# A change to a kernel

A Trainium2 kernel in raw Bass. Each change is traced through the code before it is run; then its result is given, and at the end why.

## The inputs

The reference program's inputs, by name, type and shape:

~~~text
L0_attn_x: float32 [1, 2048, 256]
L0_attn_q_a_w: float32 [682, 256]
L0_attn_q_a_ln: float32 [682]
L0_attn_q_b_w: float32 [2048, 682]
L0_attn_kv_a_w: float32 [96, 256]
L0_attn_kv_a_ln: float32 [32]
L0_attn_kv_b_w: float32 [3072, 32]
L0_attn_o_w: float32 [256, 2048]
L0_ffn_gate_w: float32 [256, 32]
L0_ffn_w_gate: float32 [32, 256, 176]
L0_ffn_w_up: float32 [32, 256, 176]
L0_ffn_w_down: float32 [32, 176, 256]
L0_ffn_sw_gate: float32 [256, 352]
L0_ffn_sw_up: float32 [256, 352]
L0_ffn_sw_down: float32 [352, 256]
L0_c: float32 [1, 256]
L0_wmod: float32 [256, 1536]
~~~

## The kernel

This version passes the check below. Parts that the changes do not touch are left out, as marked.

~~~python
from contextlib import ExitStack
import numpy as np
import concourse.bass as bass
from concourse import mybir
F32 = mybir.dt.float32
F32R = mybir.dt.float32r
F16 = mybir.dt.float16
I32 = mybir.dt.int32
U32 = mybir.dt.uint32
ALU = mybir.AluOpType
ACT = mybir.ActivationFunctionType
AX = mybir.AxisListType
ds = bass.ds
P = 128
S = 2048
D = 256
T = S // P
DK = D // P
H = 16
ROPE = 64
HALF = ROPE // 2
C = 32
QK = 128
V = 128
KA = ROPE + C
KS = KA + 1
QR = 682
RT = -(-QR // P)
RL = QR - (RT - 1) * P
HC = H * C
QC = 512
E = 32
TOPK = 6
GROUPS = 4
EPG = E // GROUPS
M = 176
MH = M // 2
RW = D + 1 + TOPK
WIN = DK * 2 * M
WOUT = 2 * D
SLOT_TILES = S * TOPK // P + E
STEPS_V = 4 * 4 + 2
MX = 2 * T
SCALE = float(1.0 / np.sqrt(np.float32(QK)))
STEPS = 32
P_SCALE = 2.0 ** 14
C_SCALE = 16.0
CP = 64
NB = 8
class Chain:
    def __init__(self, engine, semaphore):
        self.engine, self.semaphore, self.before, self.now = engine, semaphore, 0, 0
# ... lines 53 to 58 left out
        self.before, self.now = self.start + i * each, 0
    def leave(self, end, unit=1):
        assert self.now == self.each * unit, (self.now, self.each, unit)
        self.before, self.now = self.start + end * self.each, 0
def program(nc, a, out):
    top = ExitStack()
    with top:
        def sb(stack, name, cols, dt=F32, parts=P):
            return stack.enter_context(nc.sbuf_tensor(name, [parts, cols], dt))
        x = sb(top, "x", T * D)
        ident = sb(top, "ident", P)
        ones = sb(top, "ones", P)
        mod = sb(top, "mod", 6 * D)
        wov = sb(top, "wov", 4 * D)
        cbar = sb(top, "cbar", T * HC)
        slots_dram = nc.dram_tensor("expert_rows", [E * S + 4 * P, RW], F32, kind="Internal").ap()
        ranked_dram = nc.dram_tensor("ranked_out", [SLOT_TILES * P + TOPK * S, D], F32, kind="Internal").ap()
        att = ExitStack()
        with att:
            hT = sb(att, "hT", DK * S)
            weff = sb(att, "weff", DK * H * KA)
            c_hi = sb(att, "c_hi", T * CP, F16)
            c_lo = sb(att, "c_lo", T * CP, F16)
            cosq = sb(att, "cosq", S)
            sinq = sb(att, "sinq", S)
            k_hi = sb(att, "k_hi", S, F32R)
            k_lo = sb(att, "k_lo", S, F32R)
            mods_and_weights(nc, a, x, ident, ones, mod, wov, hT, weff, c_hi, c_lo, cosq, sinq, k_hi, k_lo, cbar)
            attention(nc, hT, weff, c_hi, c_lo, cosq, sinq, k_hi, k_lo, ident, slots_dram, cbar)
        ffn(nc, a, x, ident, mod, wov, cbar, slots_dram, ranked_dram, out)
def mods_and_weights(nc, a, x, ident, ones, mod, wov, hT, weff, c_hi, c_lo, cosq, sinq, k_hi, k_lo, cbar):
    st = ExitStack()
    with st:
        def sb(name, cols, dt=F32):
            return st.enter_context(nc.sbuf_tensor(name, [P, cols], dt))
        def pb(name, banks=1):
            return st.enter_context(nc.psum_tensor(name, [P, 512 * banks], F32))
        def sem(name):
            return st.enter_context(nc.semaphore(name))
# ... lines 98 to 116 left out
        rstd = sb("rstd", T)
# ... lines 118 to 141 left out
        var_ready = sem("var_ready")
# ... lines 143 to 165 left out
        block = st.enter_context(nc.Block())
        NLW = 9
# ... lines 168 to 198 left out
        def _(gp):
            step = Chain(gp, pool)
            step(gp.memset(ident[:, :], 0.0))
            step(gp.affine_select(out=ident[:, :], in_=ident[:, :], compare_op=ALU.not_equal, fill=1.0,
                                  base=0, pattern=[[-1, P]], channel_multiplier=1))
            step(gp.memset(ones[:, :], 1.0))
            step(gp.memset(k_hi[KA:KS, :].bitcast(F32), 1.0))
            step(gp.memset(k_lo[KA:KS, :].bitcast(F32), 0.0))
            step(gp.memset(fold[:, :], 0.0))
            step(gp.memset(caug[:, :], 0.0))
            step(gp.memset(caug[:, :].rearrange("p (t n) -> p t n", t=T)[:, :, C:C + 1], 1.0))
            step(gp.tensor_copy(fold[0:ROPE, :].rearrange("p (h n) -> p h n", h=H)[:, :, 0:ROPE],
                                ident[0:ROPE, 0:ROPE].rearrange("p (h n) -> p h n", h=1).to_broadcast([ROPE, H, ROPE])))
            gp.sem_inc(consts, 4)
# ... lines 213 to 461 left out
                    last = pe.matmul(pk[g % 2][C * j:C * (j + 1), 0:D], wv[:, h * C:(h + 1) * C],
                                     woT[:, h * D:(h + 1) * D], start=True, stop=True)
                last.then_inc(ov_mm, 1)
def attention(nc, hT, weff, c_hi, c_lo, cosq, sinq, k_hi, k_lo, ident, slots_dram, cbar):
    st = ExitStack()
    with st:
        def sb(name, cols, dt=F32):
            return st.enter_context(nc.sbuf_tensor(name, [P, cols], dt))
        def pb(name, cols=QC):
            return st.enter_context(nc.psum_tensor(name, [P, cols], F32))
        def sem(name):
            return st.enter_context(nc.semaphore(name))
# ... lines 474 to 505 left out
        zeroed = sem("zeroed")
        vec = sem("vec")
        def plan(g, first=False, more=True, after=True):
# ... lines 509 to 525 left out
        block = st.enter_context(nc.Block())
        @block.sync
        def _(sp):
            rows = slots_dram.rearrange("(n p r) d -> n p (r d)", p=P, r=4)
            sp.wait_ge(zero_rows, 4)
            with sp.Fori(0, E * S // (4 * P) + 1) as n:
                sp.dma_start(rows[ds(n, 1), :, :].rearrange("a p n -> (a p) n"), zeros[:, :]).then_inc(zeroed, 16)
            sp.wait_ge(zeroed, 16 * (E * S // (4 * P) + 1))
        @block.gpsimd
        def _(gp):
            gp.memset(prob_scale[:, :], float(np.log(P_SCALE))).then_inc(zero_rows, 1)
            gp.wait_ge(zero_rows, 1)
            for u in range(2):
                gp.memset(q_lo[u][KA:KS, :].bitcast(F32), 0.0).then_inc(zero_rows, 1)
                gp.wait_ge(zero_rows, u + 2)
            gp.memset(zeros[:, :], 0.0).then_inc(zero_rows, 1)
            with gp.Fori(0, H) as h:
                for s in range(STEPS):
                    n = h * STEPS + s
                    gp.wait_ge(p_ready, n + 3)
                    gp.wait_ge(o_mm, n + 1)
                    gp.tensor_tensor(prob_lo[s % NB][:, :], prob[s % 2][:, :], prob_hi[s % NB][:, :],
                                     ALU.subtract).then_inc(lo_ready, 1)
        @block.scalar
        def _(act):
            w3 = weff[:, :].rearrange("p (k n) -> p k n", k=DK)
            def copy_wq(h):
                act.copy(wq[:, :].rearrange("p (k n) -> p k n", k=DK), w3[:, :, ds(h * KA, KA)]).then_inc(wq_ready, 1)
            def head(h, more=True):
                for s in range(STEPS):
                    n = h * STEPS + s
                    act.wait_ge(s_mm, n + 1)
                    act.wait_ge(lo_ready, n + 1)
                    act.wait_ge(o_mm, n + 1)
                    act.activation(prob[s % 2][:, :], p_s[s % 2][:, :], ACT.Exp, bias=prob_scale[:, :],
                                   scale=SCALE)
                    act.activation(prob_hi[s % NB][:, :], p_s[s % 2][:, :], ACT.Exp, bias=prob_scale[:, :],
                                   scale=SCALE).then_inc(p_ready, 1)
                    if s == 9 and more:
                        act.wait_ge(x_mm, x_use(2 * h, ("project", 1)) + 1)
                        copy_wq(h + 1)
            act.preload_act_table(ACT.Exp)
            copy_wq(0)
            with act.Fori(0, H - 1) as h:
                head(h)
            head(H - 1, more=False)
# ... lines 572 to 610 left out
            def half_head(h, half, first=False, more=True, after=True):
                m = 2 * h + half
                for g in range(4):
                    if g == 0 and not first:
                        copy_out(m - 1)
                    for todo in plan(g, first, more, after):
                        for what in todo:
                            kind, c = what
                            if kind == "max":
                                maximum(c, m + 1)
                            elif kind == "turn":
                                turn(1 - half, h - (1 - half), x_use(m, what) - (0 if more else 1))
                            elif kind == "row":
                                row(c, 1 - half, x_use(m, what))
                            elif c == 1:
                                project(m + 1, 1, 1 - half, x_use(m, what))
                            else:
                                project(m + 2, 0, half, x_use(m, what))
# ... lines 629 to 681 left out
            def scores(part, kt, m, half, rows_use):
                if part == 0:
                    if kt == 0:
                        pe.wait_ge(x_used, rows_use + 2)
                    pe.wait_ge(p_ready, 16 * m + kt + 1)
                keys = slice(kt * P, (kt + 1) * P)
                kk, qq = ((k_hi, q_hi), (k_hi, q_lo), (k_lo, q_hi))[part]
                for j in range(2):
                    last = pe.matmul(p_s[kt % 2][:, j * QC:(j + 1) * QC], kk[0:KS, keys],
                                     qq[half][0:KS, j * QC:(j + 1) * QC], start=(part == 0), stop=(part == 2))
                if part == 2:
                    last.then_inc(s_mm, 1)
# ... lines 694 to 704 left out
            def half_head(h, half, first=False, more=True, after=True):
                m = 2 * h + half
                for g in range(4):
                    at = plan(g, first, more, after)
                    for slot in range(12):
                        kt, part = 4 * g + 2 + slot // 3, slot % 3
                        if kt < 16:
                            scores(part, kt, m, half, None)
                        elif more:
                            scores(part, kt - 16, m + 1, 1 - half, x_use(m, ("row", 1)))
                        for what in at[slot]:
                            kind, c = what
                            if kind == "max":
                                maximum(c, m + 1, 1 - half)
                            elif kind == "turn":
                                turn(m - 1, x_use(m, what) - (0 if more else 1))
                            elif kind == "row":
                                row(c, m + 1, x_use(m, what))
                            elif c == 1:
                                project(1, h + half, 1 - half, x_use(m, what))
                            else:
                                project(0, h + 1, half, x_use(m, what))
                    for kt in range(4 * g, 4 * g + 4):
                        weigh(kt, m)
# ... lines 729 to 744 left out
            half_head(H - 1, 0, after=False)
            half_head(H - 1, 1, more=False, after=False)
            turn(2 * H - 1, 5 * 2 * H - 1)
def ffn(nc, a, x, ident, mod, wov, cbar, slots_dram, ranked_dram, out):
    outer = ExitStack()
    with outer:
        weight = outer.enter_context(nc.sbuf_tensor("weight", [P, T * 8], F32))
        mixture(nc, a, x, ident, mod, wov, cbar, weight, slots_dram, ranked_dram)
        combine(nc, x, weight, ranked_dram, out)
def mixture(nc, a, x, ident, mod, wov, cbar, weight, slots_dram, ranked_dram):
    st = ExitStack()
    with st:
        def sb(name, cols, dt=F32, parts=P):
            return st.enter_context(nc.sbuf_tensor(name, [parts, cols], dt))
        def pb(name):
            return st.enter_context(nc.psum_tensor(name, [P, 512], F32))
        def sem(name):
            return st.enter_context(nc.semaphore(name))
        U = 8
        UNITS = 2 * T
        PADG = 16
        PADE = E + 8
        GROUP = ((0, 2), (2, 8), (8, 16))
        gate = sb("gate", DK * E)
        lower = sb("lower", P)
        ones = sb("ones2", P)
        limits = sb("limits", E * T)
        numbers = sb("numbers", 1)
        tokens = sb("tokens", T)
        own = sb("own", SLOT_TILES)
        chosen_before = sb("chosen_before", (len(GROUP) + 1) * E)
        ws = [sb("ws0", WIN + WOUT), sb("ws1", WIN + WOUT)]
        ctb = [sb("ctb0", HC), sb("ctb1", HC)]
        stats = sb("stats2", T * 6)
        mv = sb("mv2", T * 2)
        rstd = sb("rstd2", T)
# ... lines 781 to 799 left out
        picked = sb("picked", E)
# ... lines 801 to 824 left out
        p_t = p_h = bank[4:6]
        p_l, p_pos = bank[6], bank[7]
        p_r = bank[6:8]
        ld = sem("ld3")
        ld_ws = sem("ld_ws3")
        pads = sem("pads3")
        pool = sem("pool3")
# ... lines 832 to 838 left out
        var_ready = sem("var_ready3")
        root_ready = sem("root_ready3")
# ... lines 841 to 844 left out
        sc_ready = sem("sc_ready3")
# ... lines 846 to 852 left out
        slots_ready = sem("slots_ready3")
# ... lines 854 to 873 left out
        issued = sem("issued")
        ranked = [sem(f"ranked{n}") for n in range(U)]
        block = st.enter_context(nc.Block())
        NLD = 9
        CREDIT = {r_mm: U, r_used: 2, g_mm: 2, hid_ready: 2, h_mm: 2, h_used: 2, y_mm: U, y_ready: 2}
        t3 = lambda z, n=E: z[:, :].rearrange("p (t n) -> p t n", n=n)
        @block.sync
        def _(sp):
            for s, n in CREDIT.items():
                sp.sem_inc(s, n)
            for k in range(DK):
                sp.dma_start(gate[:, k * E:(k + 1) * E], a["gate"][k * P:(k + 1) * P, :]).then_inc(ld, 16)
            sp.dma_start(tokens[:, :], a["tokens"]).then_inc(ld, 16)
            sp.dma_start(lower[:, :], a["lower"]).then_inc(ld, 16)
            sp.dma_start(chosen_before[:, 0:E], a["regions"]).then_inc(ld, 16)
            sp.dma_start(limits[:, :], a["limits"]).then_inc(ld, 16)
            sp.dma_start(numbers[:, :], a["numbers"]).then_inc(ld, 16)
            sp.dma_start(own[:, :], a["own"]).then_inc(ld, 32)
            for n in range(2):
                sp.dma_start(ws[n][:, :], a["experts"][E + n, :, :]).then_inc(ld_ws, 16)
            def load_weights(i, u):
                e = sp.value_load(tile_expert[0:1, ds(i + u, 1)], min_val=0, max_val=E - 1)
                sp.wait_ge(y_mm, i + u + 1)
                sp.dma_start(w[u][:, :], a["experts"][ds(e, 1), :, :].rearrange("a p n -> (a p) n")).then_inc(w_ld[u], 16)
            def load_rows(i, u, first=False):
                r = sp.value_load(tile_row[0:1, ds(i + u, 1)], min_val=0, max_val=E * S)
                if not first:
                    sp.wait_ge(y_ready, i + u - U + 3)
                sp.dma_start(rows[u][:, :], slots_dram[ds(r, P), :]).then_inc(row_ld[u], 16)
            sp.wait_ge(tables, 2)
            for u in range(U):
                load_weights(0, u)
            sp.wait_ge(scattered, 16 * TOPK * T)
            for u in range(U):
                load_rows(0, u, first=True)
            with sp.Fori(1, SLOT_TILES // U) as trip_no:
                i = trip_no * U
                for u in range(U):
                    load_weights(i, u)
                    load_rows(i, u)
        @block.gpsimd
        def _(gp):
# ... lines 916 to 920 left out
            step(gp.memset(ekey[:, :], 2.0))
            gp.memset(epad[:, :].rearrange("p (t n) -> p t n", t=T)[:, :, E:PADE], 2.0).then_inc(pads, 1)
            gp.wait_ge(pads, 1)
            gp.wait_ge(ld, 16 * NLD)
            gp.tensor_copy(t3(hall, RW)[:, :, D], tokens[:, :]).then_inc(pads, 1)
            gp.wait_ge(pads, 2)
            gp.wait_ge(ld_ws, 32)
# ... lines 928 to 949 left out
        def _(act):
            def copy_turned(t):
                act.wait_ge(ct_mm, t + 1)
                if t >= 2:
                    act.wait_ge(att_mm, t - 1)
                act.copy(ctb[t % 2][:, :], p_ct[t % 2][:, :]).then_inc(ct_ready, 1)
# ... lines 956 to 960 left out
            act.wait_ge(col_ready, 1)
            for t in range(2):
                copy_turned(t)
            for t in range(T + 1):
                if t < T:
                    act.wait_ge(var_ready, t + 1)
                    act.activation(rstd[:, t:t + 1], rstd[:, t:t + 1], ACT.Sqrt).then_inc(root_ready, 1)
                if t >= 1:
                    act.wait_ge(t_mm, t)
                    modulate(h2T[:, (t - 1) * D:t * D], p_t[(t - 1) % 2], t_ready)
                if t + 2 < T:
                    copy_turned(t + 2)
                for g, (first, last) in enumerate(GROUP):
                    if last == t:
                        cols = slice(first * E, last * E)
                        act.wait_ge(l_mm, last)
                        act.activation(sc[:, cols], p_l[:, cols], ACT.Exp, scale=-1.0).then_inc(sc_ready, 1)
# ... lines 978 to 994 left out
            def copy_rows(n, u):
                act.wait_ge(r_mm, n + U + 1)
                act.wait_ge(g_mm, n + 1)
                modulate(rT[u % 2], p_r[u % 2], r_used)
            def silu_gate(n, u):
                act.wait_ge(g_mm, n + 3)
                act.wait_ge(hid_ready, n + 1)
                act.activation(ex[u % 2][:, :], p_g[u % 2][:, 0:M], ACT.Silu).then_inc(silued, 1)
            def copy_hidden(n, u):
                act.wait_ge(h_mm, n + 3)
                act.wait_ge(y_mm, n + U - 1)
                act.copy(hidT[u % 2][:, :], p_h[u % 2][0:MH, 0:2 * P]).then_inc(h_used, 1)
            def trip(n, u, left=U):
                copy_hidden(n, u)
                if left >= 2:
                    silu_gate(n + 2, u + 2)
                if left >= 3:
                    copy_rows(n + 3, u + 3)
            copy_rows(0, 0)
            for n in range(2):
                silu_gate(n, n)
# ... lines 1016 to 1023 left out
        def _(v):
# ... lines 1025 to 1033 left out
            def normalize(t):
                xt = x[:, t * D:(t + 1) * D]
                v.wait_ge(root_ready, t + 1)
                step(v.reciprocal(rstd[:, t:t + 1], rstd[:, t:t + 1]))
                v.tensor_scalar(hall[:, t * RW:t * RW + D], xt, mv[:, t * 2:t * 2 + 1], rstd[:, t:t + 1],
                                ALU.subtract, ALU.mult).then_inc(h_ready, 1)
            by_group = lambda z, n: z.rearrange("p (t g n) -> p t g n", t=n, g=GROUPS)
            def choose(g):
                first, last = GROUP[g]
                n = last - first
                tiles = range(first, last)
                cols = slice(first * E, last * E)
                four = slice(first * GROUPS, last * GROUPS)
                wide = lambda z: z[:, four].rearrange("p (t g n) -> p t g n", t=n, n=1).to_broadcast([P, n, GROUPS, EPG])
                v.wait_ge(sc_ready, g + 1)
                step(v.tensor_scalar(sc[:, cols], sc[:, cols], 1.0, None, ALU.add))
                step(v.reciprocal(sc[:, cols], sc[:, cols]))
                step(v.tensor_reduce(t3(gpad, PADG)[:, first:last, 0:GROUPS], by_group(sc[:, cols], n), AX.X, ALU.max))
                for t in tiles:
                    done = v.max(gtop[:, t * 8:(t + 1) * 8], gpad[:, t * PADG:t * PADG + 8])
                step(done)
                step(v.tensor_copy(t3(gkey, 8)[:, first:last, 0:2], t3(gtop, 8)[:, first:last, 0:2]))
                for t in tiles:
                    done = v.match_replace(grep[:, t * PADG:(t + 1) * PADG], gkey[:, t * 8:(t + 1) * 8],
                                           gpad[:, t * PADG:(t + 1) * PADG], -5.0)
                step(done)
                step(v.tensor_scalar(t3(gmask, GROUPS)[:, first:last], t3(grep, PADG)[:, first:last, 0:GROUPS], -5.0, None,
                                     ALU.is_equal))
                step(v.tensor_scalar(gpen[:, four], gmask[:, four], -1.0, None, ALU.add))
                step(v.tensor_tensor(by_group(tmp[:, cols], n), by_group(sc[:, cols], n), wide(gmask), ALU.mult))
                inside = t3(epad, PADE)[:, first:last, 0:E].rearrange("p t (g n) -> p t g n", g=GROUPS)
                step(v.tensor_tensor(inside, by_group(tmp[:, cols], n), wide(gpen), ALU.add))
                for t in tiles:
                    done = v.max(etop[:, t * 8:(t + 1) * 8], epad[:, t * PADE:t * PADE + E])
                step(done)
                step(v.tensor_copy(t3(ekey, 8)[:, first:last, 0:TOPK], t3(etop, 8)[:, first:last, 0:TOPK]))
                for t in tiles:
                    done = v.match_replace(erep[:, t * PADE:(t + 1) * PADE], ekey[:, t * 8:(t + 1) * 8],
                                           epad[:, t * PADE:(t + 1) * PADE], -5.0)
                step(done)
                v.tensor_scalar(t3(chosen)[:, first:last], t3(erep, PADE)[:, first:last, 0:E], -5.0, None,
                                ALU.is_equal).then_inc(chosen_ready, 1)
                v.wait_ge(chosen_ready, g + 1)
                step(v.tensor_reduce(picked[:, :], chosen[:, cols].rearrange("p (t e) -> p e t", t=n), AX.X, ALU.add))
                v.tensor_tensor(chosen_before[:, (g + 1) * E:(g + 2) * E], chosen_before[:, g * E:(g + 1) * E], picked[:, :],
                                ALU.add).then_inc(before_ready, 1)
                v.wait_ge(before_ready, g + 1)
            def place(g):
                first, last = GROUP[g]
                cols = slice(first * E, last * E)
                v.wait_ge(pos_mm, g + 1)
                step(v.scalar_tensor_tensor(out=val[:, cols], in0=p_pos[:, cols], scalar=1.0, in1=chosen[:, cols],
                                            op0=ALU.add, op1=ALU.mult))
                for t in range(first, last):
                    done = v.max(vtop[:, t * 8:(t + 1) * 8], val[:, t * E:(t + 1) * E])
                step(done)
                top = t3(vtop, 8)[:, first:last, 0:TOPK]
                step(v.tensor_scalar(t3(hall, RW)[:, first:last, D + 1:RW], top, -1.0, None, ALU.add))
                v.tensor_scalar(t3(slot, 8)[:, first:last, 0:TOPK], top, -1.0, None, ALU.add).then_inc(slots_ready, 1)
# ... lines 1093 to 1121 left out
            def weigh_tokens(j):
                if j < 0:
                    step(v.tensor_tensor(wn[:, :], sc[:, :], chosen[:, :], ALU.mult))
                    step(v.tensor_reduce(wsum[:, :], t3(wn), AX.X, ALU.add))
                    step(v.reciprocal(wsum[:, :], wsum[:, :]))
                    step(v.tensor_tensor(t3(wn), t3(wn), wsum[:, :].rearrange("p (t n) -> p t n", n=1).to_broadcast([P, T, E]),
                                         ALU.mult))
                    return
                step(v.tensor_tensor(t3(pick), t3(val), t3(vtop, 8)[:, :, j:j + 1].to_broadcast([P, T, E]), ALU.is_equal))
                step(v.tensor_tensor(pick[:, :], pick[:, :], wn[:, :], ALU.mult))
                step(v.tensor_reduce(t3(weight, 8)[:, :, j], t3(pick), AX.X, ALU.add))
            v.wait_ge(col_mm, 1)
            v.tensor_copy(mcol[:, :], p_y[0][:, :].rearrange("p (n c) -> p n c", n=4)[:, :, 0]).then_inc(col_ready, 1)
            v.wait_ge(ld, 16 * NLD)
            v.wait_ge(pads, 1)
            for t in range(T + 1):
                if t < T:
                    token_tile(t)
                if t >= 1:
                    normalize(t - 1)
                for g in range(len(GROUP) - 1):
                    if t == GROUP[g][1] + 1:
                        choose(g)
                    if t == GROUP[g][1] + 2:
                        place(g)
            choose(len(GROUP) - 1)
            place(len(GROUP) - 1)
            def shared_hid(n):
                v.wait_ge(s_silued, n + 1)
                if n >= 2:
                    v.wait_ge(sh_mm, n - 1)
                v.tensor_tensor(hid[n % 2][:, :], ex[n % 2][:, :], p_g[n % 2][:, M:2 * M], ALU.mult).then_inc(s_hid, 1)
            for n in range(2):
                shared_hid(n)
            for n in range(UNITS):
                if n + 2 < UNITS:
                    shared_hid(n + 2)
                if n == 2:
                    tile_table()
                if n == 6:
                    keep_table()
                if n % 2 == 1:
                    t = n // 2
                    v.wait_ge(sd_mm, n + 1)
                    v.tensor_tensor(x[:, t * D:(t + 1) * D], p_y[t % 2][:, 0:D], x[:, t * D:(t + 1) * D],
                                    ALU.add).then_inc(s_added, 1)
                if n % 3 == 0 and n >= 9 and n // 3 - 4 < TOPK:
                    weigh_tokens(n // 3 - 4)
            def silu(n, u):
                up = p_g[u % 2][:, M:2 * M]
                v.wait_ge(silued, n + 1)
# ... lines 1173 to 1203 left out
        def _(pe):
            def turn_att(t):
                if t >= 2:
                    pe.wait_ge(ct_ready, t - 1)
                for g in range(4):
                    last = pe.transpose(p_ct[t % 2][:, g * P:(g + 1) * P],
                                        cbar[:, t * HC + g * P:t * HC + (g + 1) * P], ident[:, :])
                last.then_inc(ct_mm, 1)
# ... lines 1212 to 1226 left out
                last.then_inc(t_mm, 1)
            def logits(t):
                pe.wait_ge(t_ready, t + 1)
                for k in range(DK):
                    last = pe.matmul(p_l[:, t * E:(t + 1) * E], h2T[:, t * D + k * P:t * D + (k + 1) * P],
                                     gate[:, k * E:(k + 1) * E], start=(k == 0), stop=(k == DK - 1))
                last.then_inc(l_mm, 1)
            def positions(g):
                first, last = GROUP[g]
                n = last - first
                pe.wait_ge(chosen_ready, g + 1)
                if g:
                    pe.wait_ge(before_ready, g)
                wide = lambda z, m: z.rearrange("p (t e) -> p t e", t=1).to_broadcast([P, m, E])
                pe.matmul(p_pos[:, first * E:last * E], lower[:, :], chosen[:, first * E:last * E], start=True, stop=False,
                          skip_group_check=True)
                for i in range(n - 1):
                    pe.matmul(p_pos[:, (first + i + 1) * E:last * E].rearrange("p (t e) -> p t e", e=E), ones[:, :],
                              wide(chosen[:, (first + i) * E:(first + i + 1) * E], n - 1 - i), start=False, stop=False,
                              skip_group_check=True)
                pe.matmul(p_pos[:, first * E:last * E].rearrange("p (t e) -> p t e", e=E), ones[:, :],
                          wide(chosen_before[:, g * E:(g + 1) * E], n), start=False, stop=True,
                          skip_group_check=True).then_inc(pos_mm, 1)
            def count_chosen():
                pe.wait_ge(before_ready, len(GROUP))
                pe.wait_ge(sc_ready, len(GROUP))
                pe.matmul(p_l[:, 0:E], ones[:, :], chosen_before[:, len(GROUP) * E:(len(GROUP) + 1) * E], start=True,
                          stop=True).then_inc(cnt_mm, 1)
            def spread_table():
                pe.wait_ge(spread_ready, 1)
                pe.matmul(p_l[:, 0:2 * P], ones[:, :], spread[:, :], start=True, stop=True).then_inc(spread_mm, 1)
            for n, part in enumerate((4, 4, 3, 3)):
                c = part * D + n % 2 * P
                last = pe.transpose(p_y[0][:, n * P:(n + 1) * P], mod[:, c:c + P], ident[:, :])
            last.then_inc(col_mm, 1)
            pe.wait_ge(ld, 16 * NLD)
            pe.wait_ge(pads, 1)
            for t in range(2):
                turn_att(t)
            pe.wait_ge(col_ready, 1)
            for t in range(T + 1):
                if t < T:
                    project(t)
                if t >= 1:
                    turn_h(t - 1)
                if t + 2 < T:
                    turn_att(t + 2)
                if t >= 1:
                    logits(t - 1)
                for g in range(len(GROUP) - 1):
                    if t == GROUP[g][1] + 2:
                        positions(g)
            def shared_gate(n):
                t = n // 2
                if n >= 2:
                    pe.wait_ge(s_hid, n - 1)
                for k in range(DK):
                    last = pe.matmul(p_g[n % 2][:, 0:2 * M], h2T[:, t * D + k * P:t * D + (k + 1) * P],
                                     ws[n % 2][:, k * 2 * M:(k + 1) * 2 * M], start=(k == 0), stop=(k == DK - 1))
                last.then_inc(sg_mm, 1)
# ... lines 1287 to 1304 left out
            pe.wait_ge(folded, 2)
            for n in range(2):
                shared_gate(n)
            positions(len(GROUP) - 1)
            count_chosen()
            pe.wait_ge(x_used, T)
            for n in range(UNITS):
                shared_turn(n)
                if n + 2 < UNITS:
                    shared_gate(n + 2)
                shared_down(n)
                if n == 4:
                    spread_table()
            def turn_rows(n, u, ring):
                pe.wait_ge(row_ld[u % U], ring)
                pe.wait_ge(r_used, n + 1)
                for k in range(DK):
                    last = pe.transpose(p_r[u % 2][:, k * P:(k + 1) * P], rows[u % U][:, k * P:(k + 1) * P], ident[:, :])
                last.then_inc(r_mm, 1)
# ... lines 1324 to 1344 left out
            def trip(i, u, ring, left=U):
                n = i + u
                turn_hidden(n, u)
                if left >= 2:
                    gate_up(n + 2, u + 2, ring + (16 if u + 2 >= U else 0))
                if left >= 3:
                    turn_rows(n + 3, u + 3, ring + (16 if u + 3 >= U else 0))
                down(n, u)
            pe.wait_ge(tables, 2)
            pe.wait_ge(s_added, T)
# ... lines 1355 to 1364 left out
def combine(nc, x, weight, ranked_dram, out):
    st = ExitStack()
    with st:
        def sb(name, cols, dt=F32):
            return st.enter_context(nc.sbuf_tensor(name, [P, cols], dt))
        def sem(name):
            return st.enter_context(nc.semaphore(name))
        B = 8
        got = [sb(f"got{n}", TOPK * D) for n in range(B)]
        loaded = [sem(f"loaded{n}") for n in range(B)]
        done = sem("done5")
        written = sem("written5")
        vec = sem("vec5")
        block = st.enter_context(nc.Block())
        @block.sync
        def _(sp):
            ranks = ranked_dram[SLOT_TILES * P:SLOT_TILES * P + TOPK * S, :].rearrange("(j t p) d -> t p j d", j=TOPK, p=P)
            for t in range(T):
                if t >= B:
                    sp.wait_ge(done, t - B + 1)
                sp.dma_start(got[t % B][:, :].rearrange("p (j d) -> p j d", j=TOPK), ranks[t, :, :, :]).then_inc(loaded[t % B], 16)
        @block.scalar
        def _(act):
            for t in range(T):
                act.wait_ge(done, t + 1)
                act.dma_start(out[t * P:(t + 1) * P, :], x[:, t * D:(t + 1) * D]).then_inc(written, 16)
            act.wait_ge(written, 16 * T)
        @block.vector
        def _(v):
            step = Chain(v, vec)
            for t in range(T):
                xt = x[:, t * D:(t + 1) * D]
                v.wait_ge(loaded[t % B], 16 * (t // B + 1))
                for j in range(TOPK):
                    sum_j = v.scalar_tensor_tensor(out=xt, in0=got[t % B][:, j * D:(j + 1) * D],
                                                   scalar=weight[:, t * 8 + j:t * 8 + j + 1], in1=xt, op0=ALU.mult, op1=ALU.add)
                    if j < TOPK - 1:
                        step(sum_j)
                sum_j.then_inc(done, 1)
def kernel(**inputs):
    import concourse.bacc as bacc
    from concourse.bass_utils import run_bass_kernel_spmd
# ... lines 1407 to 1453 left out
    for name, array in arrays.items():
        array = np.ascontiguousarray(array)
        feed[f"in_{name}"] = array
        aps[name] = nc.dram_tensor(f"in_{name}", array.shape, mybir.dt.from_np(array.dtype), kind="ExternalInput").ap()
    out = nc.dram_tensor("out", [S, D], F32, kind="ExternalOutput").ap()
# ... lines 1459 to 1462 left out
~~~

## The check

Each version is built for the chip and then run in the instruction-level simulator with its race detector on. The run must end, and the outputs must be finite and agree with the reference within bounds. A version can fail by a data race, a semaphore race, a deadlock, NaN or inf, wrong values, a read of memory that it has not written, or a refusal by the build. The simulator fills memory that was never written with NaN and refuses most reads of bytes that still belong to an earlier tile.

## Change 1, to the kernel above

~~~diff
--- before.py
+++ after.py
@@ -71,6 +71,8 @@
         mod = sb(top, "mod", 6 * D)
         wov = sb(top, "wov", 4 * D)
         cbar = sb(top, "cbar", T * HC)
+        sizes = {"gate": DK * E, "lower": P, "limits": E * T, "numbers": 1, "tokens": T, "own": SLOT_TILES, "regions": E}
+        routing = [sb(top, name, cols) for name, cols in sizes.items()]
         slots_dram = nc.dram_tensor("expert_rows", [E * S + 4 * P, RW], F32, kind="Internal").ap()
         ranked_dram = nc.dram_tensor("ranked_out", [SLOT_TILES * P + TOPK * S, D], F32, kind="Internal").ap()
         att = ExitStack()
@@ -84,8 +86,8 @@
             k_hi = sb(att, "k_hi", S, F32R)
             k_lo = sb(att, "k_lo", S, F32R)
             mods_and_weights(nc, a, x, ident, ones, mod, wov, hT, weff, c_hi, c_lo, cosq, sinq, k_hi, k_lo, cbar)
-            attention(nc, hT, weff, c_hi, c_lo, cosq, sinq, k_hi, k_lo, ident, slots_dram, cbar)
-        ffn(nc, a, x, ident, mod, wov, cbar, slots_dram, ranked_dram, out)
+            attention(nc, hT, weff, c_hi, c_lo, cosq, sinq, k_hi, k_lo, ident, a, routing, slots_dram, cbar)
+        ffn(nc, a, x, ident, mod, wov, cbar, routing, slots_dram, ranked_dram, out)
 def mods_and_weights(nc, a, x, ident, ones, mod, wov, hT, weff, c_hi, c_lo, cosq, sinq, k_hi, k_lo, cbar):
     st = ExitStack()
     with st:
@@ -462,7 +464,7 @@
                     last = pe.matmul(pk[g % 2][C * j:C * (j + 1), 0:D], wv[:, h * C:(h + 1) * C],
                                      woT[:, h * D:(h + 1) * D], start=True, stop=True)
                 last.then_inc(ov_mm, 1)
-def attention(nc, hT, weff, c_hi, c_lo, cosq, sinq, k_hi, k_lo, ident, slots_dram, cbar):
+def attention(nc, hT, weff, c_hi, c_lo, cosq, sinq, k_hi, k_lo, ident, a, routing, slots_dram, cbar):
     st = ExitStack()
     with st:
         def sb(name, cols, dt=F32):
@@ -530,7 +532,13 @@
             sp.wait_ge(zero_rows, 4)
             with sp.Fori(0, E * S // (4 * P) + 1) as n:
                 sp.dma_start(rows[ds(n, 1), :, :].rearrange("a p n -> (a p) n"), zeros[:, :]).then_inc(zeroed, 16)
-            sp.wait_ge(zeroed, 16 * (E * S // (4 * P) + 1))
+            gate, lower, limits, numbers, tokens, own, regions = routing
+            for k in range(DK):
+                sp.dma_start(gate[:, k * E:(k + 1) * E], a["gate"][k * P:(k + 1) * P, :]).then_inc(zeroed, 16)
+            for name, tensor in (("lower", lower), ("limits", limits), ("numbers", numbers), ("tokens", tokens), ("own", own),
+                                 ("regions", regions)):
+                sp.dma_start(tensor[:, :], a[name]).then_inc(zeroed, 16)
+            sp.wait_ge(zeroed, 16 * (E * S // (4 * P) + 1 + DK + 6))
         @block.gpsimd
         def _(gp):
             gp.memset(prob_scale[:, :], float(np.log(P_SCALE))).then_inc(zero_rows, 1)
@@ -745,13 +753,13 @@
             half_head(H - 1, 0, after=False)
             half_head(H - 1, 1, more=False, after=False)
             turn(2 * H - 1, 5 * 2 * H - 1)
-def ffn(nc, a, x, ident, mod, wov, cbar, slots_dram, ranked_dram, out):
+def ffn(nc, a, x, ident, mod, wov, cbar, routing, slots_dram, ranked_dram, out):
     outer = ExitStack()
     with outer:
         weight = outer.enter_context(nc.sbuf_tensor("weight", [P, T * 8], F32))
-        mixture(nc, a, x, ident, mod, wov, cbar, weight, slots_dram, ranked_dram)
+        mixture(nc, a, x, ident, mod, wov, cbar, routing, weight, slots_dram, ranked_dram)
         combine(nc, x, weight, ranked_dram, out)
-def mixture(nc, a, x, ident, mod, wov, cbar, weight, slots_dram, ranked_dram):
+def mixture(nc, a, x, ident, mod, wov, cbar, routing, weight, slots_dram, ranked_dram):
     st = ExitStack()
     with st:
         def sb(name, cols, dt=F32, parts=P):
@@ -765,14 +773,9 @@
         PADG = 16
         PADE = E + 8
         GROUP = ((0, 2), (2, 8), (8, 16))
-        gate = sb("gate", DK * E)
-        lower = sb("lower", P)
+        gate, lower, limits, numbers, tokens, own, regions = routing
         ones = sb("ones2", P)
-        limits = sb("limits", E * T)
-        numbers = sb("numbers", 1)
-        tokens = sb("tokens", T)
-        own = sb("own", SLOT_TILES)
-        chosen_before = sb("chosen_before", (len(GROUP) + 1) * E)
+        chosen_before = [regions] + [sb(f"chosen_before{n}", E) for n in range(len(GROUP))]
         ws = [sb("ws0", WIN + WOUT), sb("ws1", WIN + WOUT)]
         ctb = [sb("ctb0", HC), sb("ctb1", HC)]
         stats = sb("stats2", T * 6)
@@ -825,7 +828,6 @@
         p_t = p_h = bank[4:6]
         p_l, p_pos = bank[6], bank[7]
         p_r = bank[6:8]
-        ld = sem("ld3")
         ld_ws = sem("ld_ws3")
         pads = sem("pads3")
         pool = sem("pool3")
@@ -874,21 +876,13 @@
         issued = sem("issued")
         ranked = [sem(f"ranked{n}") for n in range(U)]
         block = st.enter_context(nc.Block())
-        NLD = 9
+        END = len(GROUP) - 1
         CREDIT = {r_mm: U, r_used: 2, g_mm: 2, hid_ready: 2, h_mm: 2, h_used: 2, y_mm: U, y_ready: 2}
         t3 = lambda z, n=E: z[:, :].rearrange("p (t n) -> p t n", n=n)
         @block.sync
         def _(sp):
             for s, n in CREDIT.items():
                 sp.sem_inc(s, n)
-            for k in range(DK):
-                sp.dma_start(gate[:, k * E:(k + 1) * E], a["gate"][k * P:(k + 1) * P, :]).then_inc(ld, 16)
-            sp.dma_start(tokens[:, :], a["tokens"]).then_inc(ld, 16)
-            sp.dma_start(lower[:, :], a["lower"]).then_inc(ld, 16)
-            sp.dma_start(chosen_before[:, 0:E], a["regions"]).then_inc(ld, 16)
-            sp.dma_start(limits[:, :], a["limits"]).then_inc(ld, 16)
-            sp.dma_start(numbers[:, :], a["numbers"]).then_inc(ld, 16)
-            sp.dma_start(own[:, :], a["own"]).then_inc(ld, 32)
             for n in range(2):
                 sp.dma_start(ws[n][:, :], a["experts"][E + n, :, :]).then_inc(ld_ws, 16)
             def load_weights(i, u):
@@ -921,7 +915,6 @@
             step(gp.memset(ekey[:, :], 2.0))
             gp.memset(epad[:, :].rearrange("p (t n) -> p t n", t=T)[:, :, E:PADE], 2.0).then_inc(pads, 1)
             gp.wait_ge(pads, 1)
-            gp.wait_ge(ld, 16 * NLD)
             gp.tensor_copy(t3(hall, RW)[:, :, D], tokens[:, :]).then_inc(pads, 1)
             gp.wait_ge(pads, 2)
             gp.wait_ge(ld_ws, 32)
@@ -961,17 +954,17 @@
             act.wait_ge(col_ready, 1)
             for t in range(2):
                 copy_turned(t)
-            for t in range(T + 1):
-                if t < T:
-                    act.wait_ge(var_ready, t + 1)
-                    act.activation(rstd[:, t:t + 1], rstd[:, t:t + 1], ACT.Sqrt).then_inc(root_ready, 1)
-                if t >= 1:
+            for t in range(T + 2):
+                if 1 <= t <= T:
                     act.wait_ge(t_mm, t)
                     modulate(h2T[:, (t - 1) * D:t * D], p_t[(t - 1) % 2], t_ready)
                 if t + 2 < T:
                     copy_turned(t + 2)
+                if t < T:
+                    act.wait_ge(var_ready, t + 1)
+                    act.activation(rstd[:, t:t + 1], rstd[:, t:t + 1], ACT.Sqrt).then_inc(root_ready, 1)
                 for g, (first, last) in enumerate(GROUP):
-                    if last == t:
+                    if last + 1 == t:
                         cols = slice(first * E, last * E)
                         act.wait_ge(l_mm, last)
                         act.activation(sc[:, cols], p_l[:, cols], ACT.Exp, scale=-1.0).then_inc(sc_ready, 1)
@@ -1006,10 +999,10 @@
                 act.copy(hidT[u % 2][:, :], p_h[u % 2][0:MH, 0:2 * P]).then_inc(h_used, 1)
             def trip(n, u, left=U):
                 copy_hidden(n, u)
+                if left >= 3:
+                    copy_rows(n + 3, u + 3)
                 if left >= 2:
                     silu_gate(n + 2, u + 2)
-                if left >= 3:
-                    copy_rows(n + 3, u + 3)
             copy_rows(0, 0)
             for n in range(2):
                 silu_gate(n, n)
@@ -1038,17 +1031,17 @@
                 v.tensor_scalar(hall[:, t * RW:t * RW + D], xt, mv[:, t * 2:t * 2 + 1], rstd[:, t:t + 1],
                                 ALU.subtract, ALU.mult).then_inc(h_ready, 1)
             by_group = lambda z, n: z.rearrange("p (t g n) -> p t g n", t=n, g=GROUPS)
-            def choose(g):
+            def scores(g):
                 first, last = GROUP[g]
                 n = last - first
-                tiles = range(first, last)
                 cols = slice(first * E, last * E)
-                four = slice(first * GROUPS, last * GROUPS)
-                wide = lambda z: z[:, four].rearrange("p (t g n) -> p t g n", t=n, n=1).to_broadcast([P, n, GROUPS, EPG])
                 v.wait_ge(sc_ready, g + 1)
                 step(v.tensor_scalar(sc[:, cols], sc[:, cols], 1.0, None, ALU.add))
                 step(v.reciprocal(sc[:, cols], sc[:, cols]))
                 step(v.tensor_reduce(t3(gpad, PADG)[:, first:last, 0:GROUPS], by_group(sc[:, cols], n), AX.X, ALU.max))
+            def best_groups(g):
+                first, last = GROUP[g]
+                tiles = range(first, last)
                 for t in tiles:
                     done = v.max(gtop[:, t * 8:(t + 1) * 8], gpad[:, t * PADG:t * PADG + 8])
                 step(done)
@@ -1057,12 +1050,21 @@
                     done = v.match_replace(grep[:, t * PADG:(t + 1) * PADG], gkey[:, t * 8:(t + 1) * 8],
                                            gpad[:, t * PADG:(t + 1) * PADG], -5.0)
                 step(done)
+            def inside_groups(g):
+                first, last = GROUP[g]
+                n = last - first
+                cols = slice(first * E, last * E)
+                four = slice(first * GROUPS, last * GROUPS)
+                wide = lambda z: z[:, four].rearrange("p (t g n) -> p t g n", t=n, n=1).to_broadcast([P, n, GROUPS, EPG])
                 step(v.tensor_scalar(t3(gmask, GROUPS)[:, first:last], t3(grep, PADG)[:, first:last, 0:GROUPS], -5.0, None,
                                      ALU.is_equal))
                 step(v.tensor_scalar(gpen[:, four], gmask[:, four], -1.0, None, ALU.add))
                 step(v.tensor_tensor(by_group(tmp[:, cols], n), by_group(sc[:, cols], n), wide(gmask), ALU.mult))
                 inside = t3(epad, PADE)[:, first:last, 0:E].rearrange("p t (g n) -> p t g n", g=GROUPS)
                 step(v.tensor_tensor(inside, by_group(tmp[:, cols], n), wide(gpen), ALU.add))
+            def best_experts(g):
+                first, last = GROUP[g]
+                tiles = range(first, last)
                 for t in tiles:
                     done = v.max(etop[:, t * 8:(t + 1) * 8], epad[:, t * PADE:t * PADE + E])
                 step(done)
@@ -1074,10 +1076,19 @@
                 v.tensor_scalar(t3(chosen)[:, first:last], t3(erep, PADE)[:, first:last, 0:E], -5.0, None,
                                 ALU.is_equal).then_inc(chosen_ready, 1)
                 v.wait_ge(chosen_ready, g + 1)
+            def count_group(g):
+                first, last = GROUP[g]
+                n = last - first
+                cols = slice(first * E, last * E)
                 step(v.tensor_reduce(picked[:, :], chosen[:, cols].rearrange("p (t e) -> p e t", t=n), AX.X, ALU.add))
-                v.tensor_tensor(chosen_before[:, (g + 1) * E:(g + 2) * E], chosen_before[:, g * E:(g + 1) * E], picked[:, :],
+                v.tensor_tensor(chosen_before[g + 1][:, :], chosen_before[g][:, :], picked[:, :],
                                 ALU.add).then_inc(before_ready, 1)
                 v.wait_ge(before_ready, g + 1)
+            def choose(g):
+                scores(g)
+                best_groups(g)
+                inside_groups(g)
+                best_experts(g)
             def place(g):
                 first, last = GROUP[g]
                 cols = slice(first * E, last * E)
@@ -1132,20 +1143,18 @@
                 step(v.tensor_reduce(t3(weight, 8)[:, :, j], t3(pick), AX.X, ALU.add))
             v.wait_ge(col_mm, 1)
             v.tensor_copy(mcol[:, :], p_y[0][:, :].rearrange("p (n c) -> p n c", n=4)[:, :, 0]).then_inc(col_ready, 1)
-            v.wait_ge(ld, 16 * NLD)
             v.wait_ge(pads, 1)
             for t in range(T + 1):
+                if t >= 1:
+                    normalize(t - 1)
                 if t < T:
                     token_tile(t)
-                if t >= 1:
-                    normalize(t - 1)
                 for g in range(len(GROUP) - 1):
                     if t == GROUP[g][1] + 1:
                         choose(g)
+                        count_group(g)
                     if t == GROUP[g][1] + 2:
                         place(g)
-            choose(len(GROUP) - 1)
-            place(len(GROUP) - 1)
             def shared_hid(n):
                 v.wait_ge(s_silued, n + 1)
                 if n >= 2:
@@ -1156,17 +1165,29 @@
             for n in range(UNITS):
                 if n + 2 < UNITS:
                     shared_hid(n + 2)
+                if n == 0:
+                    scores(END)
+                if n == 1:
+                    best_groups(END)
                 if n == 2:
+                    inside_groups(END)
+                if n == 3:
+                    best_experts(END)
+                if n == 4:
+                    count_group(END)
+                if n == 5:
+                    place(END)
+                if n == 7:
                     tile_table()
-                if n == 6:
+                if n == 10:
                     keep_table()
                 if n % 2 == 1:
                     t = n // 2
                     v.wait_ge(sd_mm, n + 1)
                     v.tensor_tensor(x[:, t * D:(t + 1) * D], p_y[t % 2][:, 0:D], x[:, t * D:(t + 1) * D],
                                     ALU.add).then_inc(s_added, 1)
-                if n % 3 == 0 and n >= 9 and n // 3 - 4 < TOPK:
-                    weigh_tokens(n // 3 - 4)
+                if n % 2 == 0 and 12 <= n < 12 + 2 * (TOPK + 1):
+                    weigh_tokens((n - 14) // 2)
             def silu(n, u):
                 up = p_g[u % 2][:, M:2 * M]
                 v.wait_ge(silued, n + 1)
@@ -1234,6 +1255,7 @@
             def positions(g):
                 first, last = GROUP[g]
                 n = last - first
+                pe.wait_ge(pads, 1)
                 pe.wait_ge(chosen_ready, g + 1)
                 if g:
                     pe.wait_ge(before_ready, g)
@@ -1245,12 +1267,12 @@
                               wide(chosen[:, (first + i) * E:(first + i + 1) * E], n - 1 - i), start=False, stop=False,
                               skip_group_check=True)
                 pe.matmul(p_pos[:, first * E:last * E].rearrange("p (t e) -> p t e", e=E), ones[:, :],
-                          wide(chosen_before[:, g * E:(g + 1) * E], n), start=False, stop=True,
+                          wide(chosen_before[g][:, :], n), start=False, stop=True,
                           skip_group_check=True).then_inc(pos_mm, 1)
             def count_chosen():
                 pe.wait_ge(before_ready, len(GROUP))
                 pe.wait_ge(sc_ready, len(GROUP))
-                pe.matmul(p_l[:, 0:E], ones[:, :], chosen_before[:, len(GROUP) * E:(len(GROUP) + 1) * E], start=True,
+                pe.matmul(p_l[:, 0:E], ones[:, :], chosen_before[len(GROUP)][:, :], start=True,
                           stop=True).then_inc(cnt_mm, 1)
             def spread_table():
                 pe.wait_ge(spread_ready, 1)
@@ -1259,20 +1281,18 @@
                 c = part * D + n % 2 * P
                 last = pe.transpose(p_y[0][:, n * P:(n + 1) * P], mod[:, c:c + P], ident[:, :])
             last.then_inc(col_mm, 1)
-            pe.wait_ge(ld, 16 * NLD)
-            pe.wait_ge(pads, 1)
             for t in range(2):
                 turn_att(t)
             pe.wait_ge(col_ready, 1)
-            for t in range(T + 1):
+            for t in range(T + 2):
                 if t < T:
                     project(t)
-                if t >= 1:
+                if t >= 2:
+                    logits(t - 2)
+                if 1 <= t <= T:
                     turn_h(t - 1)
                 if t + 2 < T:
                     turn_att(t + 2)
-                if t >= 1:
-                    logits(t - 1)
                 for g in range(len(GROUP) - 1):
                     if t == GROUP[g][1] + 2:
                         positions(g)
@@ -1305,8 +1325,6 @@
             pe.wait_ge(folded, 2)
             for n in range(2):
                 shared_gate(n)
-            positions(len(GROUP) - 1)
-            count_chosen()
             pe.wait_ge(x_used, T)
             for n in range(UNITS):
                 shared_turn(n)
@@ -1314,6 +1332,10 @@
                     shared_gate(n + 2)
                 shared_down(n)
                 if n == 4:
+                    positions(END)
+                if n == 5:
+                    count_chosen()
+                if n == 9:
                     spread_table()
             def turn_rows(n, u, ring):
                 pe.wait_ge(row_ld[u % U], ring)
@@ -1345,10 +1367,10 @@
             def trip(i, u, ring, left=U):
                 n = i + u
                 turn_hidden(n, u)
+                if left >= 3:
+                    turn_rows(n + 3, u + 3, ring + (16 if u + 3 >= U else 0))
                 if left >= 2:
                     gate_up(n + 2, u + 2, ring + (16 if u + 2 >= U else 0))
-                if left >= 3:
-                    turn_rows(n + 3, u + 3, ring + (16 if u + 3 >= U else 0))
                 down(n, u)
             pe.wait_ge(tables, 2)
             pe.wait_ge(s_added, T)
@@ -1372,35 +1394,46 @@
         B = 8
         got = [sb(f"got{n}", TOPK * D) for n in range(B)]
         loaded = [sem(f"loaded{n}") for n in range(B)]
-        done = sem("done5")
+        done = [sem(f"done5{n}") for n in range(B)]
         written = sem("written5")
         vec = sem("vec5")
+        pool = sem("pool5")
+        ours = [t for t in range(T) if t % 8 not in (1, 4, 6)]
+        theirs = [t for t in range(T) if t % 8 in (1, 4, 6)]
         block = st.enter_context(nc.Block())
         @block.sync
         def _(sp):
             ranks = ranked_dram[SLOT_TILES * P:SLOT_TILES * P + TOPK * S, :].rearrange("(j t p) d -> t p j d", j=TOPK, p=P)
             for t in range(T):
                 if t >= B:
-                    sp.wait_ge(done, t - B + 1)
+                    sp.wait_ge(done[t % B], 1)
                 sp.dma_start(got[t % B][:, :].rearrange("p (j d) -> p j d", j=TOPK), ranks[t, :, :, :]).then_inc(loaded[t % B], 16)
         @block.scalar
         def _(act):
             for t in range(T):
-                act.wait_ge(done, t + 1)
+                act.wait_ge(done[t % B], t // B + 1)
                 act.dma_start(out[t * P:(t + 1) * P, :], x[:, t * D:(t + 1) * D]).then_inc(written, 16)
             act.wait_ge(written, 16 * T)
+        def add_part(engine, t, j):
+            xt = x[:, t * D:(t + 1) * D]
+            return engine.scalar_tensor_tensor(out=xt, in0=got[t % B][:, j * D:(j + 1) * D],
+                                               scalar=weight[:, t * 8 + j:t * 8 + j + 1], in1=xt, op0=ALU.mult, op1=ALU.add)
         @block.vector
         def _(v):
             step = Chain(v, vec)
-            for t in range(T):
-                xt = x[:, t * D:(t + 1) * D]
+            for t in ours:
                 v.wait_ge(loaded[t % B], 16 * (t // B + 1))
-                for j in range(TOPK):
-                    sum_j = v.scalar_tensor_tensor(out=xt, in0=got[t % B][:, j * D:(j + 1) * D],
-                                                   scalar=weight[:, t * 8 + j:t * 8 + j + 1], in1=xt, op0=ALU.mult, op1=ALU.add)
-                    if j < TOPK - 1:
-                        step(sum_j)
-                sum_j.then_inc(done, 1)
+                for j in range(TOPK - 1):
+                    step(add_part(v, t, j))
+                add_part(v, t, TOPK - 1).then_inc(done[t % B], 1)
+        @block.gpsimd
+        def _(gp):
+            step = Chain(gp, pool)
+            for t in theirs:
+                gp.wait_ge(loaded[t % B], 16 * (t // B + 1))
+                for j in range(TOPK - 1):
+                    step(add_part(gp, t, j))
+                add_part(gp, t, TOPK - 1).then_inc(done[t % B], 1)
 def kernel(**inputs):
     import concourse.bacc as bacc
     from concourse.bass_utils import run_bass_kernel_spmd
~~~

### Trace

1. The diff, in order.
- Top level: seven tensors in `routing`, allocated in `top` and passed through `attention`, `ffn` and `mixture`.
- `attention` sync: eight further DMAs on `zeroed`; the final wait grows by `DK + 6`.
- `mixture`: own copies of those tensors go, `chosen_before` becomes a list of four, and `ld`/`NLD` go with their loads and waits.
- gpsimd: the `ld` wait before `tensor_copy` from `tokens` goes.
- ACT tile loop: `range(T + 2)`, modulate first, then copy_turned, Sqrt, and Exp of `p_l` at `last + 1 == t`.
- ACT `trip`: copy_rows before silu_gate.
- Vector: `choose` is split, normalize precedes token_tile, the last group moves into the shared loop, the tables come later and the weights start later.
- PE: `positions` waits `pads`; `logits(t - 2)` comes before `turn_h(t - 1)`; `positions(END)`, `count_chosen` and `spread_table` move; `trip` is swapped.
- `combine`: eight `done` semaphores, with t % 8 in (1, 4, 6) on gpsimd.

2. Routing loads. Does the wait cover every DMA? The Fori issues 65536/512 + 1 = 129; gate adds 2 and the named list 6, making 137. The wait is `16 * (129 + 2 + 6)`. It demands the full count, and the Trainium skill's page on DMA says only the full count means that data has landed. `own` used to increment by 32, which explains NLD = 9 for eight DMAs; it now adds 16, counted once. All seven names have a writer before `mixture`, which follows the attention block whose sync stream ends with that wait.

3. Space. The growth outside `mixture` is 64 + 128 + 512 + 1 + 16 + 128 + 32 = 881 words, 3524 bytes. The total for `mods_and_weights` cannot be formed, since its tensors are left out. Inside `mixture` the sum is unchanged: regions 32 plus 3 × 32 equals the former 128 columns.

4. `chosen_before`. `count_group(g)` reads list item g and writes g + 1; item 0 is `regions`, loaded in attention. `positions(g)` reads item g after `before_ready >= g`. `count_chosen` reads item 3 after `before_ready >= 3`. Each item is written before it is read.

5. Can the reordered tile loops deadlock? Trip t = 3. PE: project(3), logits(1), turn_h(2), turn_att(5). ACT: modulate of tile 2 (`t_mm >= 3`), copy_turned(5), Sqrt 3, Exp of group 0. Vector: normalize(2), token_tile(3), choose(0).
- normalize(2) needs root 3, from ACT trip 2.
- turn_h(2) needs normalize(2), and modulate of tile 2 needs turn_h(2).
- copy_turned(5) needs turn_att(5) and `att_mm >= 4`, that is project(3).
- Sqrt 3 needs token_tile(3), and Exp needs `l_mm >= 2`, that is logits(1).

Last trips: logits(15) at PE t = 17 needs modulate of tile 15 at ACT t = 16; Exp of group 2 at ACT t = 17 waits `l_mm >= 16`. No cycle among the printed waits. `project`, `turn_h` and `token_tile` are left out.

6. PSUM in the same loops. Exp reads bank 6:
`act.activation(sc[:, cols], p_l[:, cols], ACT.Exp, scale=-1.0).then_inc(sc_ready, 1)`
and `logits(t)` writes bank 6, `p_l[:, t * E:(t + 1) * E]`, after only `pe.wait_ge(t_ready, t + 1)`. What keeps logits(2) from writing while Exp of group 0 reads?
Before the change, Exp of group 0 stood at the end of ACT trip 2, and the modulate of tile 2, which supplies `t_ready` 3, stood in ACT trip 3. ACT is strict FIFO by the Trainium skill's TensorE page, so logits(2) had to follow Exp.
Now the modulate of tile 2 is the first item of ACT trip 3. After it come copy_turned(5), the Sqrt that waits `var_ready >= 4`, and only then Exp. `t_ready` reaches 3 before Exp starts.

7. Does something else on PE hold logits(2) back? It runs in PE trip 4, behind project(4). Earlier PE items are turn_h(2), which needs normalize(2), and turn_att(5), which waits `ct_ready >= 4`, that is copies 0 to 3. project(4) needs the copy of tile 4, made in ACT trip 2. Its other waits are unseen, but consider what follows Exp of group 0 in the graph. On ACT, modulate of tile 3 needs turn_h(3), later on PE than logits(2); copy_turned(6) needs turn_att(6), also later; Sqrt 4 needs token_tile(4), which consumes project(4). On Vector, choose(0) follows token_tile(3) and signals `chosen_ready`, waited on by `positions(0)` at the end of PE trip 4, after logits(2). normalize(3) also follows choose(0), and its consumer turn_h(3) is after logits(2) too. The printed lines give no edge from Exp to logits(2).

8. Is the overlap a conflict when columns differ? Exp of group 0 reads columns 0:64; logits(2) writes 64:96. Both lie in `bank[6]` on 128 partitions, so all four quadrants are shared. The Trainium skill's PSUM page says a TensorE write and a ScalarE access in one bank and quadrant at once collide even at disjoint columns, and that hardware neither arbitrates nor stalls. The same arises for group 1: Exp reads 64:256 in ACT trip 9 after the modulate of tile 8, and logits(8) in PE trip 10 needs only `t_ready >= 9`. Group 2 is free of it, since no logits follow.

9. Shared loop. V best_experts(END) at n = 3 follows shared_hid(5), which needs PE shared_gate(5) in PE trip 3. `positions(END)` at PE n = 4 waits `chosen_ready >= 3`, already reachable. count_group is at V n = 4, `count_chosen` at PE n = 5, place at V n = 5, and tile_table at n = 7. weigh_tokens at n = 12, 14, …, 24 gives j = -1 to 5, all seven. `tile_table`, `keep_table` and the shared helpers other than shared_hid and shared_gate are left out. `count_chosen` overwrites `p_l` only after `sc_ready >= 3`.

10. Routed trips. Both engines are swapped alike. copy_rows(n + 3) waits `g_mm >= n + 4`; with credit 2 that means gate_up through n + 1, the former user of that `rT` half. turn_rows(n + 3) waits `r_used >= n + 4`, copies through n + 1. silu_gate(n + 2) waits gate_up(n + 2), whose rows were copied a trip earlier. No cycle is visible; `gate_up` is left out.

11. `combine`. Each `done[t % B]` gets increments from one engine, since t and t + 8 share a residue. sync waits 1 and ACT waits t // 8 + 1. gpsimd operands `got`, `x` and `weight` are all SBUF, so the no-PSUM rule is met. The x columns of the two engines are disjoint, and each add but a tile's last passes through a Chain (its `__call__` is left out). The Trainium skill does not say whether gpsimd takes this three-operand form, so a build refusal is a small remaining doubt.

12. Weighing. The loads, list, shared loop, routed trips and `combine` close on printed lines. Step 7's finding does not: moving Exp behind the modulate that releases the next logits removed the only order between ACT's read and PE's write of bank 6. It first arises at group 0, with logits(2). The forecast is an unordered PSUM bank access; what could spare it is a detector that compares only bytes, or an unseen wait inside `project`.

Verdict before the run: it fails with a data race (chance of passing: 21 in 100).

### Result

The version was refused by the build.

~~~text
ValueError: I-8531: Engine Pool is invalid for TensorScalarPtr instruction. Must be DVE. A scalar_tensor_tensor runs only on the Vector engine (DVE), and the compiler refuses the program. Use nc.vector.scalar_tensor_tensor
  line 761, in ffn: combine(nc, x, weight, ranked_dram, out)
  line 1429, in combine: @block.gpsimd
  line 1435, in _: step(add_part(gp, t, j))
  line 1419, in add_part: return engine.scalar_tensor_tensor(out=xt, in0=got[t % B][:, j * D:(j + 1) * D],
~~~

## Trying a fix

Step 11 raised this refusal only as a doubt. Line 1419, `return engine.scalar_tensor_tensor(...)`, is reached from line 1435, `step(add_part(gp, t, j))`, inside `@block.gpsimd` (line 1429). I-8531 says that this form runs only on DVE. Change 1 set it off by giving the tiles with t % 8 in (1, 4, 6) to gpsimd. A repair must multiply and add there in forms Pool takes, each step chained. `tensor_tensor`, which gpsimd already runs in `attention`, does: one broadcast multiply of `got`, then six adds into `x`. Moving the tiles back would undo the split. The refusal also hides what steps 6 to 8 found: `logits(2)` and `logits(8)` can write bank 6 while Exp of groups 0 and 1 reads it. They need `sc_ready` 1 and 2 first.

~~~diff
--- before.py
+++ after.py
@@ -1249,4 +1249,7 @@
             def logits(t):
                 pe.wait_ge(t_ready, t + 1)
+                for g in range(len(GROUP) - 1):
+                    if t == GROUP[g][1]:
+                        pe.wait_ge(sc_ready, g + 1)
                 for k in range(DK):
                     last = pe.matmul(p_l[:, t * E:(t + 1) * E], h2T[:, t * D + k * P:t * D + (k + 1) * P],
@@ -1431,8 +1434,14 @@
             step = Chain(gp, pool)
             for t in theirs:
+                xt = x[:, t * D:(t + 1) * D]
+                parts = got[t % B][:, :].rearrange("p (j d) -> p j d", j=TOPK)
+                shares = weight[:, t * 8:t * 8 + TOPK].rearrange("p (j n) -> p j n", n=1).to_broadcast([P, TOPK, D])
                 gp.wait_ge(loaded[t % B], 16 * (t // B + 1))
-                for j in range(TOPK - 1):
-                    step(add_part(gp, t, j))
-                add_part(gp, t, TOPK - 1).then_inc(done[t % B], 1)
+                step(gp.tensor_tensor(parts, parts, shares, ALU.mult))
+                for j in range(TOPK):
+                    sum_j = gp.tensor_tensor(xt, got[t % B][:, j * D:(j + 1) * D], xt, ALU.add)
+                    if j < TOPK - 1:
+                        step(sum_j)
+                sum_j.then_inc(done[t % B], 1)
 def kernel(**inputs):
     import concourse.bacc as bacc
~~~

No `scalar_tensor_tensor` is left on gpsimd; the multiply and five adds are chained, and the sixth add signals `done`, so `got` is not reloaded early. No space or semaphore is added. The new PE waits close no visible cycle: Exp of group 0 needs PE items of trips up to 3, group 1 up to 9, while the waits stand in trips 4 and 10. The left-out helpers and whether Pool takes the broadcast multiply remain as risks. A pass is likely. Chance of passing: 82 in 100.

The patched version passed the check.

The run confirms that the build takes the multiply and adds on gpsimd and that the outputs stay within bounds; the patched version was not run on a chip. It cures the refusal and keeps the split, at the price of a seventh Pool instruction per tile. The `sc_ready` waits hold all PE work from `logits(2)` and `logits(8)` on behind Exp. No run tested them alone, so neither that hazard nor their need is proven.

## Why change 1 failed

The rule that decides the case comes from the message: `scalar_tensor_tensor` builds on the Vector engine only. Before the change `combine` issued it as `v.scalar_tensor_tensor`, so the rule was met. Buffers, semaphores and schedule play no part, and the program is refused before any run. The `sc_ready` waits in `logits` have nothing to do with this message; they order PSUM accesses that the refused build never executed.

On a chip. The build refuses this version, so no program exists and nothing reaches a chip.

The trace in hindsight. Step 11 went wrong. It reached the gpsimd adds, checked that the operands lie in SBUF, and left a build refusal as "a small remaining doubt", although the build judges the instruction's legality on its engine before any race can occur. The print gave a warning, not proof: the other `scalar_tensor_tensor` calls shown, in `place` and in the old `combine`, are issued on `v`, and the gpsimd compute lines shown before the change use memset, affine_select, tensor_copy and tensor_tensor. Step 12 then ranked a possible race above it.

Steps 6 to 8 name a second hazard, in `p_l`. The printed lines show no edge from Exp to the next group's logits, but `project` is left out and may hold one. The patched version adds an edge with `pe.wait_ge(sc_ready, g + 1)` at the first tile of groups 1 and 2. Whether the check would have reported it without that wait was not run. Step 8's "Group 2 is free of it" holds.

No step asked whether `positions(g)` could write bank `p_pos` while `place(g - 1)` still read it. The printed lines order the two: `positions(g)` waits `chosen_ready >= g + 1`, which the Vector engine signals in `best_experts(g)`, after `place(g - 1)`.

To carry over. When a change moves an instruction to another engine through a helper that takes the engine as an argument, check that this instruction form exists on that engine before tracing semaphores: here `scalar_tensor_tensor` builds on the Vector engine only.
